# A change to a kernel

A Trainium2 kernel in Tile. Each change is traced through the code before it is run; then its result is given, and at the end why.

## The inputs

From the reference program:

~~~python
kernel_name = 'mk_recurrent_d1_jaxref_r4_487fc5'
def setup_inputs(seed: int=0):
    np.random.seed(seed)
    _w = jnp.asarray
    def _L0_attn_setup():
        import jax, jax.numpy as jnp
        import numpy as np
        HIDDEN = 512
        KEY = 512
        EPS = 1e-05
        key = jax.random.key(seed)
        k1, k2, k3 = jax.random.split(key, 3)
        B, S = (4, 512)
        x = jax.random.normal(k1, (B, S, HIDDEN), dtype=jnp.float32)
        bq = 1.0 / np.sqrt(HIDDEN)
        qkv = jax.random.uniform(k2, (HIDDEN, KEY * 3), minval=-bq, maxval=bq, dtype=jnp.float32)
        bo = 1.0 / np.sqrt(KEY)
        o_proj = jax.random.uniform(k3, (KEY, HIDDEN), minval=-bo, maxval=bo, dtype=jnp.float32)
        gamma = jnp.ones((HIDDEN,), dtype=jnp.float32)
        beta = jnp.zeros((HIDDEN,), dtype=jnp.float32)
        return {'x': x, 'qkv': qkv, 'o_proj': o_proj, 'gamma': gamma, 'beta': beta}
    _L0_attn_in = _L0_attn_setup()
    def _L0_ffn_setup():
        import jax, jax.numpy as jnp
        import numpy as np
        E, TOP_K, D, H = (8, 2, 512, 352)
        B, S = (2, 512)
        key = jax.random.key(seed)
        ks = jax.random.split(key, 8)
        x = jax.random.normal(ks[0], (B, S, D), dtype=jnp.float32)
        gate_w = jax.random.normal(ks[1], (E, D), dtype=jnp.float32) * (1.0 / np.sqrt(D))
        gate_b = jax.random.normal(ks[2], (E,), dtype=jnp.float32) * 0.01
        bias = jnp.zeros((E,), dtype=jnp.float32)
        w1 = jax.random.normal(ks[3], (E, H, D), dtype=jnp.float32) * (1.0 / np.sqrt(D))
        b1 = jax.random.normal(ks[4], (E, H), dtype=jnp.float32) * 0.01
        w2 = jax.random.normal(ks[5], (E, D, H), dtype=jnp.float32) * (1.0 / np.sqrt(H))
        b2 = jax.random.normal(ks[6], (E, D), dtype=jnp.float32) * 0.01
        return {'x': x, 'gate_w': gate_w, 'gate_b': gate_b, 'bias': bias, 'w1': w1, 'b1': b1, 'w2': w2, 'b2': b2}
    _L0_ffn_in = _L0_ffn_setup()
    _d = {'L0_attn_x': _L0_attn_in['x'], 'L0_attn_qkv': _L0_attn_in['qkv'], 'L0_attn_o_proj': _L0_attn_in['o_proj'], 'L0_attn_gamma': _L0_attn_in['gamma'], 'L0_attn_beta': _L0_attn_in['beta'], 'L0_ffn_gate_w': _L0_ffn_in['gate_w'], 'L0_ffn_gate_b': _L0_ffn_in['gate_b'], 'L0_ffn_bias': _L0_ffn_in['bias'], 'L0_ffn_w1': _L0_ffn_in['w1'], 'L0_ffn_b1': _L0_ffn_in['b1'], 'L0_ffn_w2': _L0_ffn_in['w2'], 'L0_ffn_b2': _L0_ffn_in['b2']}
    _x0 = _d['L0_attn_x']
    _d['L0_attn_x'] = jax.random.normal(jax.random.fold_in(jax.random.key(seed), 1), (2, 2048, 512), dtype=_x0.dtype)
    del _x0
    return _d
~~~

## The kernel

This version passes the check below. Parts that the changes do not touch are left out, as marked.

~~~python
import math
from contextlib import ExitStack
import concourse.bass as bass
import concourse.tile as tile
from concourse import mybir
from concourse.bass import ts
from concourse.masks import make_identity
from concourse._compat import with_exitstack
F32 = mybir.dt.float32
BF16 = mybir.dt.bfloat16
I32 = mybir.dt.int32
U16 = mybir.dt.uint16
AF = mybir.ActivationFunctionType
ALU = mybir.AluOpType
AX = mybir.AxisListType
PSUM = bass.MemoryType.PSUM
DRAM = bass.MemoryType.DRAM
P = 128
EPS = 1e-5
HUGE = 3.0e38
@with_exitstack
def gated_attention_moe(
# ... lines 23 to 37 left out
):
    nc = tc.nc
    B, S, D = x.shape
    E, _, H = w1_t.shape
    KEY = o_proj.shape[0]
    NT = B * S // P
    BT = 4
    TB = BT * P
    NB = NT // BT
    NBB = S // TB
    ND = D // P
    NK = KEY // P
    HCH = [(h, min(P, H - h)) for h in range(0, H, P)]
    NH = len(HCH)
    HL = HCH[-1][1]
    HALF = P // 2
    FULL = -((E * (P - 1) - 2 * NT * P) // P)
    NS = -(-((2 * NT * P + E * (HALF - 1)) // HALF) // 2)
    NSP = NS + NS % 2
    NJ = FULL + 2 * (NS - FULL)
    assert HL < P and HL % 32 == 0 and D == 512 and TB == 512
    xb = x.rearrange("b (n p) d -> p (b n) d", p=P)
    ob = out.rearrange("b (n p) d -> p (b n) d", p=P)
    dram = ctx.enter_context(tc.tile_pool(name="dram", bufs=1, space=DRAM))
    ZW = 2 * D + 32
    zu_d = dram.tile([NT * P, ZW], U16, name="zu_d")
    y_d = dram.tile([NS * P, D], F32, name="y_d")
    kt_d = [dram.tile([P, ND, TB], F32, name=f"kt_d{b}") for b in range(NB)]
    qt_d = [dram.tile([P, ND, TB], F32, name=f"qt_d{b}") for b in range(NB)]
    v_d = [dram.tile([P, BT, D], F32, name=f"v_d{b}") for b in range(NB)]
    zu_rows = zu_d.rearrange("(n p) d -> p n d", p=P)
    y_rows = y_d.rearrange("(n p) d -> p n d", p=P)
    const = ctx.enter_context(tc.tile_pool(name="const", bufs=1))
    ident = const.tile([P, P], F32, name="ident")
    make_identity(nc, ident)
    gam = const.tile([P, ND], F32, name="gam")
    bet = const.tile([P, ND], F32, name="bet")
    posi = [const.tile([P, NT], I32, name=f"posi{k}") for k in range(2)]
    share = [const.tile([P, 1, NT], F32, name=f"share{k}") for k in range(2)]
    toki = const.tile([P, NSP], I32, name="toki")
    eidi = const.tile([P, NJ], I32, name="eidi")
    b1sel = const.tile([P, NH, NJ], F32, name="b1sel")
    xscale = const.tile([P, NT], F32, name="xscale")
    xshift = const.tile([P, NT], F32, name="xshift")
    def rstd_of(pool, v, n, tag):
        def small(t):
            return pool.tile([P, BT, n], F32, name=f"{t}_{tag}", tag=f"{t}_{tag}")
# ... lines 85 to 96 left out
    w1p = wp.enter_context(tc.tile_pool(name="w1p", bufs=1))
    w1 = w1p.tile([P, E, ND, H], F32, name="w1")
    stage_a = ExitStack()
    right = lambda st, **k: st.enter_context(tc.tile_pool(side="right", **k))
    psum = lambda st, **k: st.enter_context(tc.tile_pool(space=PSUM, **k))
# ... lines 102 to 105 left out
    wqk = mp.tile([P, ND, D], F32, name="wqk")
    wvo = mp.tile([P, ND, D], F32, name="wvo")
# ... lines 108 to 115 left out
    zus = [zup.tile([P, ZW], U16, name=f"zu_{i}", tag=f"zu_{i}", bufs=1) for i in range(BT)]
# ... lines 117 to 119 left out
    def load(b):
        xt = xp.tile([P, BT, D], F32, name=f"x_{b}", tag="x")
        for t in range(BT):
            nc.sync.dma_start(out=xt[:, t, :], in_=xb[:, b * BT + t, :])
        xin[b] = xt
    GW = P // ND
    gw = const.tile([P, ND, GW], F32, name="gw")
    nc.vector.memset(gw, 0.0)
    b1s = const.tile([P, NH, E], F32, name="b1s")
    nc.vector.memset(b1s, 0.0)
    gb = const.tile([P, E, 1], F32, name="gb")
    gbias = const.tile([P, E, 1], F32, name="gbias")
    def load_small():
        nc.sync.dma_start(out=gam, in_=gamma)
        nc.sync.dma_start(out=bet, in_=beta)
        nc.sync.dma_start(out=gw[:, :, :E], in_=gate_wt.rearrange("(c p) e -> p c e", p=P))
        for c, (h0, hn) in enumerate(HCH):
            nc.sync.dma_start(out=b1s[:hn, c, :], in_=b1_t[h0 : h0 + hn, :])
        nc.sync.dma_start(out=gb[:, :, 0], in_=gate_b.to_broadcast([P, E]))
        nc.sync.dma_start(out=gbias[:, :, 0], in_=gate_bias.to_broadcast([P, E]))
    def load_w1(e):
        nc.sync.dma_start(
            out=w1[:, e, :, :], in_=w1_t[e].rearrange("(c p) h -> p c h", p=P)
        )
    fold_st = ExitStack()
    raw = right(fold_st, name="raw", bufs=1)
    srcs = [qkv_t[i * KEY : (i + 1) * KEY, :] for i in range(3)] + [o_proj]
    parts = [raw.tile([P, NK, D], F32, name=f"w_{i}", tag=f"w_{i}") for i in range(4)]
    def load_raw(c, pair):
        for i, queue in zip(pair, (nc.sync, nc.scalar)):
            queue.dma_start(out=parts[i][:, c, :], in_=srcs[i][ts(c, P), :])
    def fold(dst, lhs, rhs, scale):
        pws = [ps_p.tile([P, D], F32, name=f"pw_{r}", tag="pp") for r in range(ND)]
        for c in range(NK):
            for r in range(ND):
                nc.tensor.matmul(
                    pws[r], lhsT=lhs[:, c, ts(r, P)], rhs=rhs[:, c, :],
                    start=(c == 0), stop=(c == NK - 1),
                )
        for r in range(ND):
            nc.scalar.mul(dst[:, r, :], pws[r], scale)
    sc = const.tile([P, E, NT], F32, name="sc")
    kts, zts, ratios, zs_of, zuts, pgs = {}, {}, {}, {}, {}, {}
    BY_TE = 1
    def norm(b):
        xt = xin.pop(b)
        mv = sm.tile([P, BT, 2], F32, name=f"mv_{b}", tag="mv")
        for t in range(BT):
            st = sm.tile([P, 6], F32, name=f"st_{b}_{t}", tag="st")
            nc.vector.bn_stats(st, xt[:, t, :])
            nc.vector.bn_aggr(mv[:, t, :], st)
        va = sm.tile([P, BT, 2], F32, name=f"va_{b}", tag="va")
# ... lines 172 to 175 left out
        rs = rstd_of(sm, va, 2, "a")
        zs = []
        for t in range(BT):
            z = zp.tile([P, D], F32, name=f"z_{b}_{t}", tag="z")
# ... lines 180 to 183 left out
        ratio = sm.tile([P, BT, 1], F32, name=f"ratio_{b}", tag="ratio", bufs=4)
# ... lines 185 to 191 left out
        for t in range(BT):
# ... lines 193 to 198 left out
            if b >= BY_TE:
                zuT = zup.tile([P, 2 * ND, P], U16, name=f"zuT_{b}_{t}", tag="zuT", bufs=BT + 2)
# ... lines 201 to 206 left out
    def keys(b):
        zs = zs_of.pop(b)
        zT = ztp.tile([P, ND, TB], F32, name=f"zT_{b}", tag="zT")
        kT = kp.tile([P, ND, TB], F32, name=f"kT_{b}", tag="kT")
        if b < BY_TE:
            for c in range(ND):
                pt = ps_t.tile([P, TB], F32, name=f"pz_{b}_{c}", tag="pt")
# ... lines 214 to 229 left out
    def score(b):
        zT = zts.pop(b)
        pg = ps_g.tile([P, TB], F32, name=f"pg_{b}", tag="pg")
        for c in range(ND):
            nc.tensor.matmul(
                pg[c * GW : (c + 1) * GW, :], lhsT=gw[:, c, :], rhs=zT[:, c, :],
                start=True, stop=True,
            )
        pgs[b] = pg
    def sum_scores(b):
        part = zp.tile([P, TB], F32, name=f"part_{b}", tag="part", bufs=1)
        nc.scalar.copy(part, pgs.pop(b))
        pgs[b] = part
    def keep_scores(b):
        part, ratio = pgs.pop(b), ratios.pop(b)
        pgt = ps_g.tile([P, BT, ND, GW], F32, name=f"pgt_{b}", tag="pgt")
# ... lines 246 to 249 left out
        sums = sm.tile([P, E, BT], F32, name=f"sums_{b}", tag="sums")
# ... lines 251 to 257 left out
    def unit(b, u):
        kT = kts[b]
        po = ps_p.tile([P, TB], F32, name=f"pj_{b}_{u}", tag="pp")
# ... lines 261 to 272 left out
        o = stg.tile([P, TB], F32, name=f"j_{b}_{u}", tag="stg")
        nc.scalar.copy(o, po)
        nc.scalar.dma_start(out=(qt_d if u < ND else v_d)[b][:, r, :], in_=o)
    GROUP = 8
    def route():
        with ExitStack() as rt:
            rp = rt.enter_context(tc.tile_pool(name="rp", bufs=1))
            hot = rt.enter_context(tc.tile_pool(name="hot", bufs=2))
            ps_r = psum(rt, name="ps_r", bufs=1)
            G = [P, E, NT]
            rank = rp.tile(G, F32, name="rank")
            for e in range(E):
                nc.gpsimd.memset(rank[:, e, :], float(E - e))
            tri = rp.tile([P, P], BF16, name="tri")
# ... lines 287 to 291 left out
            ones_b = rp.tile([P, P], BF16, name="ones_b")
            nc.gpsimd.memset(ones_b, 1.0)
            ones = rp.tile([P, E * NT], F32, name="ones")
            nc.gpsimd.memset(ones, 1.0)
            def counting(name, n, step=1, cm=0, dt=F32):
                i = rp.tile([P, n], I32, name=f"{name}_i")
                nc.gpsimd.iota(i, pattern=[[step, n]], base=0, channel_multiplier=cm)
                f = rp.tile([P, n], dt, name=name)
                nc.vector.tensor_copy(f, i)
                return f
            full = counting("full", NT, step=P)
            half_i = rp.tile([P, NJ], I32, name="half_i")
# ... lines 304 to 307 left out
            half = rp.tile([P, NJ], F32, name="half")
# ... lines 309 to 313 left out
            nc.vector.tensor_tensor(sc, sc, gbias.to_broadcast(G), ALU.add)
            def over_e(dst, src, op):
                nc.vector.tensor_reduce(dst, src.rearrange("p e t -> p t e"), AX.X, op)
            def best(scores, k):
                m = rp.tile([P, 1, NT], F32, name=f"m{k}")
                over_e(m[:, 0, :], scores, ALU.max)
                oh = rp.tile(G, F32, name=f"oh{k}")
                nc.vector.tensor_tensor(oh, scores, m.to_broadcast(G), ALU.is_equal)
                nc.vector.tensor_tensor(oh, oh, rank, ALU.mult)
                w = rp.tile([P, 1, NT], F32, name=f"w{k}")
                over_e(w[:, 0, :], oh, ALU.max)
                nc.vector.tensor_tensor(oh, oh, w.to_broadcast(G), ALU.is_equal)
                return m, oh
            m1, oh1 = best(sc, 1)
            sc2 = rp.tile(G, F32, name="sc2")
# ... lines 329 to 332 left out
            ex = rp.tile([P, 1, NT], F32, name="ex")
# ... lines 334 to 338 left out
            chosen = rp.tile(G, BF16, name="chosen")
# ... lines 340 to 342 left out
            cum = ps_r.tile([P, E * NT], F32, name="cum")
            nc.tensor.matmul(cum, lhsT=tri, rhs=flat, start=True, stop=True)
            tot_p = ps_r.tile([P, E * NT], F32, name="tot_p")
            nc.tensor.matmul(tot_p, lhsT=ones_b, rhs=flat, start=True, stop=True)
            tot = rp.tile([P, E * NT], F32, name="tot")
            nc.vector.tensor_copy(tot, tot_p)
            incl = rp.tile(G, F32, name="incl")
# ... lines 350 to 352 left out
            excl = rp.tile(G, F32, name="excl")
# ... lines 354 to 356 left out
            count = rp.tile([P, E, 1], F32, name="count")
# ... lines 358 to 360 left out
            short = rp.tile([P, E, 1], F32, name="short")
            nc.vector.tensor_scalar(short, count, 1.0 - P, None, ALU.add)
            more = rp.tile([P, E, NT], F32, name="more")
# ... lines 364 to 366 left out
            halves = rp.tile([P, 2, E, 1], F32, name="halves")
            nc.vector.tensor_reduce(halves[:, 0, :, 0], more, AX.X, ALU.add)
            nc.vector.tensor_scalar(halves[:, 0], halves[:, 0], 2.0, None, ALU.mult)
            rest = rp.tile([P, E, 1], F32, name="rest")
# ... lines 371 to 377 left out
            behind = rp.tile([P, 2, E, 1], F32, name="behind")
# ... lines 379 to 382 left out
            first = rp.tile([P, 2, E, 1], F32, name="first")
            nc.vector.tensor_tensor(first, behind, halves, ALU.subtract)
            shift = rp.tile([P, E, 1], F32, name="shift")
# ... lines 386 to 388 left out
            end = rp.tile([P, E, 1], F32, name="end")
            nc.vector.tensor_scalar(end, behind[:, 0], float(HALF), None, ALU.mult)
            jump = rp.tile([P, E, 1], F32, name="jump")
            nc.vector.scalar_tensor_tensor(
                jump, first[:, 1], float(HALF), end, ALU.mult, ALU.subtract
            )
            nc.vector.tensor_tensor(
# ... lines 396 to 401 left out
            inv_p = ps_r.tile([P, 2, NSP], F32, name="inv_p")
            yield 4
            groups = []
            def invert():
                at, which, k, t0 = groups.pop()
                for i in range(GROUP):
                    nc.tensor.matmul(
                        inv_p, lhsT=at[:, i, :], rhs=which[:, i, :, :],
                        start=(k == 0 and t0 + i == 0), stop=(k == 1 and t0 + i == NT - 1),
                    )
            for k, oh in enumerate((oh1, oh2)):
                nc.vector.tensor_tensor(oh, oh, excl, ALU.mult)
                pos = rp.tile([P, NT], F32, name=f"pos{k}")
                over_e(pos, oh, ALU.add)
                nc.vector.tensor_copy(posi[k], pos)
                parts_i = rp.tile([P, 2, NT], I32, name=f"parts_i{k}")
# ... lines 418 to 421 left out
                part = rp.tile([P, 2, NT], BF16, name=f"part{k}")
                nc.vector.tensor_copy(part, parts_i)
                for t0 in range(0, NT, GROUP):
                    def along(v, n):
                        return v[:, t0 : t0 + GROUP].unsqueeze(2).to_broadcast([P, GROUP, n])
                    at = hot.tile([P, GROUP, P], BF16, name=f"at_{k}_{t0}", tag="at")
                    nc.vector.tensor_tensor(
# ... lines 429 to 431 left out
                    mine = hot.tile([P, GROUP, NSP], BF16, name=f"mine_{k}_{t0}", tag="mine")
# ... lines 433 to 436 left out
                    which = hot.tile([P, GROUP, 2, NSP], BF16, name=f"which_{k}_{t0}", tag="which")
                    for i in range(2):
                        nc.vector.tensor_tensor(
                            which[:, :, i, :], mine, along(tok[i], NSP), ALU.mult
                        )
                    groups.append((at, which, k, t0))
                    yield 1
                    invert()
            yield 1
            inv = rp.tile([P, 2, NSP], F32, name="inv")
            nc.vector.tensor_copy(inv, inv_p)
            tokf = rp.tile([P, NSP], F32, name="tokf")
# ... lines 449 to 454 left out
            GS = [P, E, NJ]
            ge = rp.tile(GS, F32, name="ge")
            begun = []
            for k in range(2):
                nc.vector.tensor_tensor(
                    ge, half.unsqueeze(1).to_broadcast(GS), first[:, k].to_broadcast(GS), ALU.is_ge
                )
                n = rp.tile([P, NJ], F32, name=f"begun{k}")
                over_e(n, ge, ALU.add)
                begun.append(n)
            eid = rp.tile([P, NJ], F32, name="eid")
            nc.vector.scalar_tensor_tensor(eid, begun[1], 0.0, begun[0], ALU.is_equal, ALU.mult)
# ... lines 467 to 471 left out
            for c in range(NH):
                for e in range(E):
                    if e == 0:
                        nc.vector.tensor_scalar(
                            b1sel[:, c, :], ge[:, e, :], b1s[:, c, e : e + 1], None, ALU.mult
                        )
                    else:
                        nc.vector.scalar_tensor_tensor(
                            b1sel[:, c, :], ge[:, e, :], b1s[:, c, e : e + 1], b1sel[:, c, :],
                            ALU.mult, ALU.add,
                        )
    def both(b):
        score(b)
        sum_scores(b)
    units = [(b, u) for b in range(NB) for u in range(2 * ND)]
    between = {}
    def put(i, f, *args):
        between.setdefault(i, []).append((f, args))
    STEP = 6
    ROUTE = 22
    LAST = len(units) - ROUTE - 1
    put(1, keep_scores, 0)
    for b in range(1, NB):
        at = LAST - 5 - STEP * (NB - 1 - b) if b > 1 else 1
        put(at, keys, b)
        put(at + 3, both, b)
# ... lines 498 to 518 left out
    for i in range(LAST + 1):
        unit(*units.pop(0))
        for f, args in between.pop(i, []):
            f(*args)
    norm_a.close()
    w2p = wp.enter_context(tc.tile_pool(name="w2p", bufs=1, reuse_waits="tile"))
    w2 = w2p.tile([P, E, NH, D], F32, name="w2")
    full_rows = (NH - 1) * P
    def load_w2(e):
        nc.sync.dma_start(
            out=w2[:, e, : NH - 1, :],
            in_=w2_t[e, :full_rows, :].rearrange("(c p) d -> p c d", p=P),
        )
        nc.sync.dma_start(out=w2[:HL, e, NH - 1, :], in_=w2_t[e, full_rows:, :])
        nc.sync.dma_start(out=w2[HL : HL + 1, e, NH - 1, :], in_=b2[e : e + 1, :])
    st = ExitStack()
    xsp = st.enter_context(tc.tile_pool(name="xsp", bufs=6))
    xss = {}
    FIRST = 5
    def gather(i):
        xs = xsp.tile([P, ZW], U16, name=f"xs_{i}", tag="xs")
        nc.gpsimd.indirect_dma_start(
            out=xs, out_offset=None, in_=zu_d,
            in_offset=bass.IndirectOffsetOnAxis(ap=toki[:, i : i + 1], axis=0),
        )
        xss[i] = xs
    w2_left = list(range(E))
    done = LAST
    for n in route():
        for _ in range(n):
            unit(*units.pop(0))
            done += 1
            for f, args in between.pop(done, []):
                f(*args)
            if not between and w2_left:
                load_w2(w2_left.pop(0))
    att = ctx.enter_context(ExitStack())
    aks, aqs, avs = {}, {}, {}
    def fetch(store, pool, src, name, tag):
        def part(b, c):
            if c == 0:
                store[b] = pool().tile([P, src[b].shape[1], src[b].shape[2]], F32, name=f"{name}_{b}", tag=tag)
            nc.sync.dma_start(out=store[b][:, c, :], in_=src[b][:, c, :])
        return part
    def fetch_q(n, c):
        b, t = divmod(seq[2 * n] // 2, BT // 2)
        if c == 0:
            aqs[seq[2 * n] // 2] = qp2.tile([P, ND, 2 * P], F32, name=f"q2_{n}", tag="qT")
        half = slice(c * ND // 2, (c + 1) * ND // 2)
        nc.sync.dma_start(
            out=aqs[seq[2 * n] // 2][:, half, :], in_=qt_d[b][:, half, ts(t, 2 * P)]
        )
    assert B == 2 and NBB == 4
    seq = [t for t in reversed(range(NBB * BT))]
    seq += [NBB * BT + t for t in (8, 9, 0, 1, 10, 11, 2, 3, 4, 5, 6, 7, 12, 13, 14, 15)]
    assert all(seq[s] // 2 == seq[s + 1] // 2 for s in range(0, NT, 2))
    fetch_k = fetch(aks, lambda: kp2, kt_d, "k2", "kT")
    fetch_v = fetch(avs, lambda: vp, v_d, "v2", "v")
    NQ = 4
    early = [(fetch_k, b, c) for b in range(NBB) for c in range(ND)]
    early += [(fetch_q, n, c) for n in range(NQ) for c in range(2)]
    NHU = 4
    DOWN = 3
    xtp = st.enter_context(tc.tile_pool(name="xtp", bufs=2))
    hp = st.enter_context(tc.tile_pool(name="hp", bufs=2))
    yp = st.enter_context(tc.tile_pool(name="yp", bufs=3))
    htp = st.enter_context(tc.tile_pool(name="htp", bufs=1))
    hus = []
    for i in range(NHU):
        hu = htp.tile([P, 2, NH * P], U16, name=f"hu_{i}", tag=f"hu_{i}")
        nc.gpsimd.memset(hu[:, :, H:], 0)
        nc.gpsimd.memset(hu[:, 1, H : H + 1], 0x3F80)
        hus.append(hu)
    xhs, xts, phs, huTs, hts, experts = {}, {}, {}, {}, {}, {}
    def turn(i):
        xh = xtp.tile([P, 2 * ND, P], U16, name=f"xhT_{i}", tag="xhT", bufs=3)
        nc.sync.dma_start_transpose(out=xh, in_=xss[i][:, : 2 * D])
        xhs[i] = xh
    def join(i):
        xT = xtp.tile([P, ND, P], F32, name=f"xT_{i}", tag="xT")
        nc.vector.tensor_copy(
            xT.bitcast(U16).rearrange("p c (t h) -> p c t h", h=2),
            xhs.pop(i).rearrange("p (h c) t -> p c t h", h=2),
        )
        xts[i] = xT
    def places(i):
        if i < FULL:
            return [(slice(0, P), i)]
        return [(slice(k * HALF, (k + 1) * HALF), 2 * i - FULL + k) for k in range(2)]
    def expert(j, engine):
        return nc.values_load(
            eidi[0:1, j : j + 1], engines=[engine], min_val=0, max_val=E - 1,
            skip_runtime_bounds_check_because="a sum of E comparisons, the first of them true, less one",
        )
    def copy_w1(i):
        if i >= FULL:
            ev = expert(places(i)[1][1], mybir.EngineType.Activation)
            nc.scalar.copy(w1c, w1[:, bass.ds(ev, 1), :, :].rearrange("p o c h -> p (o c) h"))
    def copy_w2(i):
        if i >= FULL:
            ev = expert(places(i)[1][1], mybir.EngineType.DVE)
            for rows, c in ((P, slice(0, NH - 1)), (HL + 1, slice(NH - 1, NH))):
                nc.vector.tensor_copy(
                    w2c[:rows, c, :],
                    w2[:rows, bass.ds(ev, 1), c, :].rearrange("p o c d -> p (o c) d"),
                )
    def up(i):
        ev = experts[i] = expert(places(i)[0][1], mybir.EngineType.PE)
        xT = xts.pop(i)
        ph = ps_a.tile([P, TB], F32, name=f"ph_{i}", tag="a")[:, :H]
        for c in range(ND):
            rhs = [w1[:, bass.ds(ev, 1), c, :].rearrange("p o h -> p (o h)")]
            rhs += [w1c[:, c, :] for _ in places(i)[1:]]
            for k, (at, _) in enumerate(places(i)):
                nc.tensor.matmul(
                    ph[at, :], lhsT=xT[:, c, at], rhs=rhs[k],
                    start=(c == 0), stop=(c == ND - 1),
                )
        phs[i] = ph
    def turn_h(i):
        h = hp.tile([P, H], F32, name=f"h_{i}", tag="h")
        nc.scalar.mul(h, phs.pop(i), xss.pop(i)[:, 2 * D : 2 * D + 2].bitcast(F32))
        hu = hus[i % NHU]
        nc.gpsimd.tensor_copy(
            hu[:, :, :H], h.bitcast(U16).rearrange("p (d h) -> p h d", h=2)
        )
        huT = hp.tile([P, 2 * NH, P], U16, name=f"huT_{i}", tag="huT", bufs=3)
        nc.sync.dma_start_transpose(out=huT, in_=hu.rearrange("p h d -> p (h d)"))
        huTs[i] = huT
    def join_h(i):
        ht = hp.tile([P, NH, P], F32, name=f"ht_{i}", tag="ht", bufs=3)
        nc.vector.tensor_copy(
            ht.bitcast(U16).rearrange("p c (t h) -> p c t h", h=2),
            huTs.pop(i).rearrange("p (h c) t -> p c t h", h=2),
        )
        for c, (h0, hn) in enumerate(HCH):
            for at, j in places(i):
                nc.scalar.activation(
                    ht[:hn, c, at], ht[:hn, c, at], AF.Silu, bias=b1sel[:hn, c, j : j + 1]
                )
        hts[i] = ht
    def down(i):
        ht = hts.pop(i)
        ev = experts.pop(i)
        py = ps_b.tile([P, D], F32, name=f"py_{i}", tag="b")
        for c, (_, hn) in enumerate(HCH):
            k = hn + 1 if c == NH - 1 else hn
            rhs = [w2[:k, bass.ds(ev, 1), c, :].rearrange("p o d -> p (o d)")]
            rhs += [w2c[:k, c, :] for _ in places(i)[1:]]
            for n, (at, _) in enumerate(places(i)):
                nc.tensor.matmul(
                    py[at, :], lhsT=ht[:k, c, at], rhs=rhs[n],
                    start=(c == 0), stop=(c == NH - 1),
                )
        pys[i] = py
    def keep_y(i):
        y = yp.tile([P, D], F32, name=f"y_{i}", tag="y")
        nc.vector.tensor_copy(y, pys.pop(i))
        nc.sync.dma_start(out=y_rows[:, i, :], in_=y)
    pys = {}
    def experts_step(i):
        def at(f, k):
            if 0 <= i + k < NS:
                f(i + k)
# ... lines 683 to 692 left out
        at(down, -DOWN)
    widths, scored, halves, turned, sums, gates, outs = {}, {}, {}, {}, {}, {}, {}
    OUT = 4
    def place(s):
        b, t = divmod(seq[s], BT)
        return b, t, b - b % NBB
    def chunk_scores(s, j):
        b, t, first = place(s)
        w = widths[s][j]
        ps = ps_a.tile([P, TB], F32, name=f"ps_{s}_{j}", tag="a")
        for c in range(ND):
            nc.tensor.matmul(
                ps[:, :w], lhsT=aqs[seq[s] // 2][:, c, ts(t % 2, P)], rhs=aks[first + j][:, c, :w],
                start=(c == 0), stop=(c == ND - 1),
            )
        if first + j == b:
            nc.vector.tensor_tensor(ps[:, w - P : w], ps[:, w - P : w], keep, ALU.min)
        nc.vector.tensor_reduce(scored[s][0][:, j : j + 1], ps[:, :w], AX.X, ALU.max)
        scored[s][2].append(ps)
    def begin_scores(s):
        b, t, first = place(s)
        widths[s] = [TB] * (b - first) + [(t + 1) * P]
        mx = sm.tile([P, NBB], F32, name=f"mx_{s}", tag="mx")
        nm = sm.tile([P, 1], F32, name=f"nm_{s}", tag="nm")
        scored[s] = mx, nm, []
    def end_scores(s):
        mx, nm, _ = scored[s]
        nc.vector.tensor_reduce(nm, mx[:, : len(widths[s])], AX.X, ALU.max, negate=True)
    for i in range(-5, 0):
        experts_step(i)
        for _ in range(min(2, len(units) - 1) if i < -1 else len(units)):
            unit(*units.pop(0))
    stage_a.close()
    kp2 = right(att, name="kp2", bufs=NBB)
    qp2 = right(att, name="qp2", bufs=NQ)
    ps_b = psum(att, name="ps_b", bufs=2)
    ps_a = psum(att, name="ps_a", bufs=6)
    sm = right(att, name="sm2", bufs=4)
    wcp = right(st, name="wcp", bufs=1)
    w1c = wcp.tile([P, ND, H], F32, name="w1c")
    w2c = wcp.tile([P, NH, D], F32, name="w2c")
    keep = sm.tile([P, P], F32, name="keep", tag="keep", bufs=1)
# ... lines 735 to 739 left out
    for i in range(NS):
        experts_step(i)
        if i >= 8 and i % 2 == 0 and early:
            f, b, c = early.pop(0)
            f(b, c)
    begin_scores(0)
    for j in range(len(widths[0])):
        chunk_scores(0, j)
    for i in range(NS, NS + DOWN + 2):
# ... lines 749 to 751 left out
    st.close()
    wp.close()
    left = lambda **k: att.enter_context(tc.tile_pool(reuse_waits="tile", **k))
    pp = left(name="pp", bufs=4)
    php = left(name="php", bufs=4)
    tp = left(name="tp", bufs=2 * NBB)
    vp = left(name="vp2", bufs=NBB + 1)
    op = left(name="op", bufs=4)
    def exponentials(s):
        _, nm, chunks = scored.pop(s)
        rs = sm.tile([P, NBB], F32, name=f"rs_{s}", tag="rs")
        sums[s], halves[s], turned[s] = rs, [], []
        for j, w in enumerate(widths[s]):
            pr = pp.tile([P, TB], F32, name=f"pr_{s}_{j}", tag="pr")
            nc.scalar.activation(
                pr[:, :w], chunks[j][:, :w], AF.Exp, bias=nm, accum_out=rs[:, j : j + 1]
            )
            pu = php.tile([P, 2 * TB], U16, name=f"pu_{s}_{j}", tag="pu")
            nc.gpsimd.tensor_copy(
                pu[:, : 2 * w].rearrange("p (h d) -> p h d", h=2),
                pr[:, :w].bitcast(U16).rearrange("p (d h) -> p h d", h=2),
            )
            puT = php.tile([P, 2 * BT, P], U16, name=f"puT_{s}_{j}", tag="puT", bufs=6)
            nc.sync.dma_start_transpose(out=puT[:, : 2 * w // P, :], in_=pu[:, : 2 * w])
            halves[s].append(puT)
    def join_p(s, j):
        w = widths[s][j]
        pT = tp.tile([P, TB], F32, name=f"pT_{s}_{j}", tag="pT")
        nc.vector.tensor_copy(
            pT[:, :w].bitcast(U16).rearrange("p (i t h) -> p i t h", t=P, h=2),
            halves[s][j][:, : 2 * w // P, :].rearrange("p (h i) t -> p i t h", h=2),
        )
        turned[s].append(pT)
    def values(s):
        first = place(s)[2]
        po = ps_b.tile([P, D], F32, name=f"po_{s}", tag="b")
        pairs = [(j, i) for j, w in enumerate(widths[s]) for i in range(w // P)]
        for k, (j, i) in enumerate(pairs):
            nc.tensor.matmul(
                po, lhsT=turned[s][j][:, ts(i, P)], rhs=avs[first + j][:, i, :],
                start=(k == 0), stop=(k == len(pairs) - 1),
            )
        outs[s] = po
    def divisor(s):
        ri = sm.tile([P, 1], F32, name=f"ri_{s}", tag="ri")
        nc.vector.tensor_reduce(ri, sums[s][:, : len(widths[s])], AX.X, ALU.add)
        nc.vector.reciprocal(ri, ri)
        sums[s] = ri
    def fetch_inputs(s):
        n = seq[s]
        xt = op.tile([P, D], F32, name=f"xo_{s}", tag="xo", bufs=6)
        nc.sync.dma_start(out=xt, in_=xb[:, n, :])
        gates[s] = [xt]
    rows = {}
    def gather_y(s):
        n = seq[s]
        for k in range(2):
            y = op.tile([P, D], F32, name=f"yg{k}_{s}", tag=f"yg{k}")
            nc.gpsimd.indirect_dma_start(
                out=y, out_offset=None, in_=y_d,
                in_offset=bass.IndirectOffsetOnAxis(ap=posi[k][:, n : n + 1], axis=0),
            )
            rows[s, k] = y
    def gate(s):
        g = op.tile([P, 2, D], F32, name=f"g_{s}", tag="g", bufs=4)
        for i in range(2):
            w = [share[k][:, 0, seq[s + i] : seq[s + i] + 1] for k in range(2)]
            nc.vector.tensor_scalar(g[:, i, :], rows.pop((s + i, 0)), w[0], None, ALU.mult)
            nc.vector.scalar_tensor_tensor(
                g[:, i, :], rows.pop((s + i, 1)), w[1], g[:, i, :], ALU.mult, ALU.add
            )
            gates[s + i].append(g[:, i, :])
        nc.scalar.activation(g, g, AF.Silu)
    def attended(s):
        o = op.tile([P, D], F32, name=f"o_{s}", tag="o", bufs=3)
        n = seq[s]
        nc.scalar.activation(
            o, outs[s], AF.Identity, scale=sums[s], bias=xshift[:, n : n + 1]
        )
        nc.vector.scalar_tensor_tensor(
            o, gates[s][0], xscale[:, n : n + 1], o, ALU.mult, ALU.add
        )
        outs[s] = o
    def emit(s):
        xt, g = gates.pop(s)
        o = outs.pop(s)
        nc.gpsimd.tensor_tensor(o, o, g, ALU.mult)
        nc.gpsimd.tensor_tensor(o, o, xt, ALU.add)
        nc.sync.dma_start(out=ob[:, seq[s], :], in_=o)
    AHEAD = range(NT - 2, NT)
    def make_ahead(s):
        xt, g = gates[s]
        n = seq[s]
        w = op.tile([P, D], F32, name=f"w_{s}", tag="w", bufs=2)
        nc.vector.tensor_scalar(w, g, xscale[:, n : n + 1], 1.0, ALU.mult, ALU.add)
        nc.vector.tensor_tensor(xt, xt, w, ALU.mult)
        nc.vector.scalar_tensor_tensor(
            xt, g, xshift[:, n : n + 1], xt, ALU.mult, ALU.add
        )
    def emit_ahead(s):
        xt, g = gates.pop(s)
        o = op.tile([P, D], F32, name=f"o_{s}", tag="o", bufs=3)
        nc.vector.scalar_tensor_tensor(o, outs.pop(s), sums[s], g, ALU.mult, ALU.mult)
        nc.vector.tensor_tensor(o, o, xt, ALU.add)
        nc.sync.dma_start(out=ob[:, seq[s], :], in_=o)
    K = NBB
    parts_b = [(0, fetch_v, 0), (1, fetch_v, 1), (1, fetch_v, 2), (2, fetch_v, 3),
               (3, fetch_v, K + 2), (4, fetch_k, K + 2), (7, fetch_v, K + 1), (8, fetch_k, K + 1),
               (11, fetch_v, K), (12, fetch_k, K), (15, fetch_v, K + 3), (16, fetch_k, K + 3)]
    parts_b = [(s, f, b, c) for s, f, b in parts_b for c in range(ND)]
    parts_b += [(2 * n - 5, fetch_q, n, c) for n in range(NQ, NT // 2) for c in range(2)]
    parts_b.sort(key=lambda part: part[0])
    def fetch_parts(s, most):
        while parts_b and most and parts_b[0][0] <= s:
            _, f, b, c = parts_b.pop(0)
            f(b, c)
            most -= 1
    for s in range(NT + OUT + 2):
        if s < NT and s:
            begin_scores(s)
        if s < 3:
            fetch_parts(s, 2 * ND)
        for k in range(NT):
            if s == (NT - 5 if k in AHEAD else k + 1):
                fetch_inputs(k)
        if 0 <= s - 3 < NT:
            (emit_ahead if s - 3 in AHEAD else attended)(s - 3)
        if 0 <= s - OUT < NT and s - OUT not in AHEAD:
            emit(s - OUT)
        late = s - 1 if 0 <= s - 1 < NT else None
        joins = list(range(len(widths[late]))) if late is not None else []
        if s < NT:
            for j in range(len(widths[s])):
                if s:
                    chunk_scores(s, j)
                if joins:
                    join_p(late, joins.pop(0))
        for j in joins:
            join_p(late, j)
        if 0 <= s - 1 < NT:
            divisor(s - 1)
        if s < NT:
            if s:
                end_scores(s)
            exponentials(s)
            fetch_parts(s, 4)
        for k in range(0, NT, 2):
            if s == (k - 1 if k in AHEAD else k + 3):
                gate(k)
        for k in range(0, NT, 2):
            if s == (k - 3 if k in AHEAD else k + 1):
                gather_y(k)
                gather_y(k + 1)
        for k in AHEAD:
            if s == min(k, NT - 2):
                make_ahead(k)
        if 0 <= s - 2 < NT:
            values(s - 2)
    att.close()
def _layouts(i):
    import numpy as np
    a = {k: np.asarray(v) for k, v in i.items()}
    cols = lambda v: v.reshape(-1, P).T
    laid = {
        "x": a["L0_attn_x"],
        "qkv_t": a["L0_attn_qkv"].T,
        "o_proj": a["L0_attn_o_proj"],
        "gamma": cols(a["L0_attn_gamma"]),
        "beta": cols(a["L0_attn_beta"]),
        "gate_wt": a["L0_ffn_gate_w"].T,
        "gate_b": a["L0_ffn_gate_b"][None],
        "gate_bias": a["L0_ffn_bias"][None],
        "w1_t": a["L0_ffn_w1"].transpose(0, 2, 1),
        "b1_t": a["L0_ffn_b1"].T,
        "w2_t": a["L0_ffn_w2"].transpose(0, 2, 1),
        "b2": a["L0_ffn_b2"],
    }
    return {k: np.ascontiguousarray(v) for k, v in laid.items()}
def kernel(**inputs):
    import concourse.bacc as _bacc
# ... lines 932 to 934 left out
    for name, a in _layouts(inputs).items():
        arrays[f"in_{name}_dram"] = a
        args.append(
            nc.dram_tensor(
                f"in_{name}_dram", a.shape, mybir.dt.from_np(a.dtype), kind="ExternalInput"
            ).ap()
        )
    shape = arrays["in_x_dram"].shape
    args.append(nc.dram_tensor("out_0_dram", shape, F32, kind="ExternalOutput").ap())
    with tile.TileContext(nc) as tc:
        gated_attention_moe(tc, *args)
    r = _run(nc, [arrays], core_ids=[0])
    return r.results[0]["out_0_dram"]
~~~

## The check

Each version is built for the chip and then run in the instruction-level simulator with its race detector on. The run must end, and the outputs must be finite and agree with the reference within bounds. A version can fail by a data race, a semaphore race, a deadlock, NaN or inf, wrong values, a read of memory that it has not written, or a refusal by the build. The simulator fills memory that was never written with NaN and refuses most reads of bytes that still belong to an earlier tile. Tile gives a tile its slot at its first write; tiles of one tag take their slots in the order in which the code first writes them, while other ready work may be reordered; a deadlock over slots is found when the kernel is built.

## Change 1, to the kernel above

~~~diff
--- before.py
+++ after.py
@@ -570,11 +570,11 @@
         )
     assert B == 2 and NBB == 4
     seq = [t for t in reversed(range(NBB * BT))]
-    seq += [NBB * BT + t for t in (8, 9, 0, 1, 10, 11, 2, 3, 4, 5, 6, 7, 12, 13, 14, 15)]
+    seq += [NBB * BT + t for t in (6, 7, 0, 1, 4, 5, 2, 3, 8, 9, 10, 11, 12, 13, 14, 15)]
     assert all(seq[s] // 2 == seq[s + 1] // 2 for s in range(0, NT, 2))
     fetch_k = fetch(aks, lambda: kp2, kt_d, "k2", "kT")
     fetch_v = fetch(avs, lambda: vp, v_d, "v2", "v")
-    NQ = 4
+    NQ = 3
     early = [(fetch_k, b, c) for b in range(NBB) for c in range(ND)]
     early += [(fetch_q, n, c) for n in range(NQ) for c in range(2)]
     NHU = 4
@@ -725,8 +725,8 @@
     stage_a.close()
     kp2 = right(att, name="kp2", bufs=NBB)
     qp2 = right(att, name="qp2", bufs=NQ)
-    ps_b = psum(att, name="ps_b", bufs=2)
-    ps_a = psum(att, name="ps_a", bufs=6)
+    ps_b = psum(att, name="ps_b", bufs=3)
+    ps_a = psum(att, name="ps_a", bufs=5)
     sm = right(att, name="sm2", bufs=4)
     wcp = right(st, name="wcp", bufs=1)
     w1c = wcp.tile([P, ND, H], F32, name="w1c")
@@ -752,15 +752,16 @@
     st.close()
     wp.close()
     left = lambda **k: att.enter_context(tc.tile_pool(reuse_waits="tile", **k))
-    pp = left(name="pp", bufs=4)
-    php = left(name="php", bufs=4)
-    tp = left(name="tp", bufs=2 * NBB)
-    vp = left(name="vp2", bufs=NBB + 1)
-    op = left(name="op", bufs=4)
+    pp = left(name="pp", bufs=3)
+    php = left(name="php", bufs=3)
+    tp = left(name="tp", bufs=3)
+    vp = left(name="vp2", bufs=NBB)
+    cp = left(name="cp", bufs=1)
+    op = left(name="op", bufs=2)
     def exponentials(s):
         _, nm, chunks = scored.pop(s)
         rs = sm.tile([P, NBB], F32, name=f"rs_{s}", tag="rs")
-        sums[s], halves[s], turned[s] = rs, [], []
+        sums[s], halves[s] = rs, []
         for j, w in enumerate(widths[s]):
             pr = pp.tile([P, TB], F32, name=f"pr_{s}_{j}", tag="pr")
             nc.scalar.activation(
@@ -771,27 +772,118 @@
                 pu[:, : 2 * w].rearrange("p (h d) -> p h d", h=2),
                 pr[:, :w].bitcast(U16).rearrange("p (d h) -> p h d", h=2),
             )
-            puT = php.tile([P, 2 * BT, P], U16, name=f"puT_{s}_{j}", tag="puT", bufs=6)
+            puT = php.tile([P, 2 * BT, P], U16, name=f"puT_{s}_{j}", tag="puT", bufs=5)
             nc.sync.dma_start_transpose(out=puT[:, : 2 * w // P, :], in_=pu[:, : 2 * w])
             halves[s].append(puT)
     def join_p(s, j):
         w = widths[s][j]
-        pT = tp.tile([P, TB], F32, name=f"pT_{s}_{j}", tag="pT")
+        if j == 0:
+            turned[s] = tp.tile([P, NBB * TB], F32, name=f"pT_{s}", tag="pT")
         nc.vector.tensor_copy(
-            pT[:, :w].bitcast(U16).rearrange("p (i t h) -> p i t h", t=P, h=2),
+            turned[s][:, j * TB : j * TB + w].bitcast(U16).rearrange("p (i t h) -> p i t h", t=P, h=2),
             halves[s][j][:, : 2 * w // P, :].rearrange("p (h i) t -> p i t h", h=2),
         )
-        turned[s].append(pT)
     def values(s):
+        po = ps_b.tile([P, D], F32, name=f"po_{s}", tag="b")
+        product(po, s, 0, place_keys(s), slice(0, D))
+        outs[s] = po
+    def place_keys(s):
+        return place(s)[1] + 1 + (place(s)[0] - place(s)[2]) * BT
+    def product(dst, s, k0, k1, cols, start=True):
         first = place(s)[2]
-        po = ps_b.tile([P, D], F32, name=f"po_{s}", tag="b")
-        pairs = [(j, i) for j, w in enumerate(widths[s]) for i in range(w // P)]
-        for k, (j, i) in enumerate(pairs):
+        for k in range(k0, k1):
             nc.tensor.matmul(
-                po, lhsT=turned[s][j][:, ts(i, P)], rhs=avs[first + j][:, i, :],
-                start=(k == 0), stop=(k == len(pairs) - 1),
-            )
-        outs[s] = po
+                dst, lhsT=turned[s][:, ts(k, P)], rhs=avs[first + k // BT][:, k % BT, cols],
+                start=(start and k == k0), stop=(k == k1 - 1),
+            )
+    LO, HI = slice(0, D // 2), slice(D // 2, D)
+    FAST = (0, 1, 2, 3, 12, 13, 14, 15)
+    avts, combos, seven = {}, {}, {}
+    def combine_v(b):
+        n = 1 if b % NBB == NBB - 1 else 2
+        v = avs[b].rearrange("p (i h) d -> p i h d", h=2)[:, :n]
+        t = cp.tile([P, n, 4, D // 2], F32, name=f"vT_{b}", tag=f"vT{n}", bufs=(1 if n == 1 else NBB - 1))
+        t1, t2, t3, t4 = (t[:, :, i, :] for i in range(4))
+        b11, b12, b21, b22 = (v[:, :, h, c] for h in range(2) for c in (LO, HI))
+        nc.vector.tensor_tensor(t1, b12, b11, ALU.subtract)
+        nc.vector.tensor_tensor(t2, b22, t1, ALU.subtract)
+        nc.vector.tensor_tensor(t3, b22, b12, ALU.subtract)
+        nc.vector.tensor_tensor(t4, b21, t2, ALU.subtract)
+        avts[b] = t
+    def combine_p(s):
+        m = min(place_keys(s), place_keys(s + 1)) // 2
+        assert m < 2 * NBB
+        a1, a2 = (
+            turned[s + i][:, : 2 * m * P].rearrange("p (k h q) -> p k h q", h=2, q=P)
+            for i in range(2)
+        )
+        a11, a12, a21, a22 = a1[:, :, 0], a1[:, :, 1], a2[:, :, 0], a2[:, :, 1]
+        s1, s2, s4 = (
+            cp.tile([P, 2 * NBB - 1, P], F32, name=f"s{i}_{s}", tag=f"s{i}")[:, :m] for i in (1, 2, 4)
+        )
+        nc.vector.tensor_tensor(s1, a21, a22, ALU.add)
+        nc.vector.tensor_tensor(a21, a11, a21, ALU.subtract)
+        nc.vector.tensor_tensor(s2, s1, a11, ALU.subtract)
+        nc.vector.tensor_tensor(s4, a12, s2, ALU.subtract)
+        combos[s] = m, a11, a12, a22, s1, s2, a21, s4
+    def chain(dst, a, v, stop=True):
+        n = a.shape[1]
+        for k in range(n):
+            nc.tensor.matmul(
+                dst, lhsT=a[:, k], rhs=v(k), start=(k == 0), stop=(stop and k == n - 1)
+            )
+    def vt(s, i):
+        return lambda k: avts[place(s)[2] + k // 2][:, k % 2, i, :]
+    def raw(s, half, cols):
+        return lambda k: avs[place(s)[2] + k // 2][:, 2 * (k % 2) + half, cols]
+    def bank(s, name):
+        return ps_b.tile([P, D], F32, name=f"{name}_{s}", tag="b")
+    def half_d(s, name):
+        return cp.tile([P, D // 2], F32, name=f"{name}_{s}", tag=name)
+    def add(out, a, b):
+        nc.vector.tensor_tensor(out, a, b, ALU.add)
+    def values_first(s):
+        p16, u2 = bank(s, "p16"), half_d(s, "u2")
+        chain(p16[:, LO], combos[s][1], raw(s, 0, LO))
+        nc.scalar.copy(u2, p16[:, LO])
+        seven[s] = p16, u2
+    def values_begin(s):
+        _, _, _, _, _, s2, s3, _ = combos[s]
+        p16, u2 = seven[s]
+        p75, o1, u3 = bank(s, "p75"), op.tile([P, D], F32, name=f"o_{s}", tag="o", bufs=4), half_d(s, "u3")
+        chain(p75[:, LO], s3, vt(s, 2))
+        chain(p16[:, HI], s2, vt(s, 1))
+        nc.scalar.copy(o1[:, LO], u2)
+        add(u2, p16[:, HI], u2)
+        add(u3, p75[:, LO], u2)
+        seven[s] = p75, u2, u3, o1
+    def values_end(s):
+        m, _, a12, a22, s1, _, _, s4 = combos.pop(s)
+        p75, u2, u3, o1 = seven.pop(s)
+        o2 = op.tile([P, D], F32, name=f"o_{s + 1}", tag="o", bufs=4)
+        k1, k2 = place_keys(s), place_keys(s + 1)
+        chain(p75[:, HI], s1, vt(s, 0))
+        add(o2[:, HI], p75[:, HI], u3)
+        add(u2, p75[:, HI], u2)
+        p24 = bank(s, "p24")
+        chain(p24[:, LO], a12, raw(s, 1, LO), stop=False)
+        product(p24[:, LO], s, 2 * m, k1, LO, start=False)
+        add(o1[:, LO], p24[:, LO], o1[:, LO])
+        chain(p24[:, HI], a22, vt(s, 3), stop=False)
+        product(p24[:, HI], s + 1, 2 * m, k2, LO, start=False)
+        add(o2[:, LO], p24[:, HI], u3)
+        p03 = bank(s, "p03")
+        product(p03[:, LO], s + 1, 2 * m, k2, HI)
+        add(o2[:, HI], p03[:, LO], o2[:, HI])
+        if s + 1 in AHEAD:
+            emit_ahead(s + 1, o2, slice(0, D))
+            emit_ahead(s, o1, LO)
+        chain(p03[:, HI], s4, raw(s, 1, HI), stop=False)
+        product(p03[:, HI], s, 2 * m, k1, HI, start=False)
+        add(o1[:, HI], p03[:, HI], u2)
+        if s in AHEAD:
+            emit_ahead(s, o1, HI)
+        outs[s], outs[s + 1] = o1, o2
     def divisor(s):
         ri = sm.tile([P, 1], F32, name=f"ri_{s}", tag="ri")
         nc.vector.tensor_reduce(ri, sums[s][:, : len(widths[s])], AX.X, ALU.add)
@@ -799,7 +891,7 @@
         sums[s] = ri
     def fetch_inputs(s):
         n = seq[s]
-        xt = op.tile([P, D], F32, name=f"xo_{s}", tag="xo", bufs=6)
+        xt = op.tile([P, D], F32, name=f"xo_{s}", tag="xo", bufs=5)
         nc.sync.dma_start(out=xt, in_=xb[:, n, :])
         gates[s] = [xt]
     rows = {}
@@ -813,7 +905,7 @@
             )
             rows[s, k] = y
     def gate(s):
-        g = op.tile([P, 2, D], F32, name=f"g_{s}", tag="g", bufs=4)
+        g = op.tile([P, 2, D], F32, name=f"g_{s}", tag="g", bufs=2)
         for i in range(2):
             w = [share[k][:, 0, seq[s + i] : seq[s + i] + 1] for k in range(2)]
             nc.vector.tensor_scalar(g[:, i, :], rows.pop((s + i, 0)), w[0], None, ALU.mult)
@@ -823,8 +915,8 @@
             gates[s + i].append(g[:, i, :])
         nc.scalar.activation(g, g, AF.Silu)
     def attended(s):
-        o = op.tile([P, D], F32, name=f"o_{s}", tag="o", bufs=3)
         n = seq[s]
+        o = outs[s] if s // 2 in FAST else op.tile([P, D], F32, name=f"o_{s}", tag="o", bufs=4)
         nc.scalar.activation(
             o, outs[s], AF.Identity, scale=sums[s], bias=xshift[:, n : n + 1]
         )
@@ -842,44 +934,55 @@
     def make_ahead(s):
         xt, g = gates[s]
         n = seq[s]
-        w = op.tile([P, D], F32, name=f"w_{s}", tag="w", bufs=2)
+        w = op.tile([P, D], F32, name=f"w_{s}", tag="w", bufs=1)
         nc.vector.tensor_scalar(w, g, xscale[:, n : n + 1], 1.0, ALU.mult, ALU.add)
         nc.vector.tensor_tensor(xt, xt, w, ALU.mult)
         nc.vector.scalar_tensor_tensor(
             xt, g, xshift[:, n : n + 1], xt, ALU.mult, ALU.add
         )
-    def emit_ahead(s):
-        xt, g = gates.pop(s)
-        o = op.tile([P, D], F32, name=f"o_{s}", tag="o", bufs=3)
-        nc.vector.scalar_tensor_tensor(o, outs.pop(s), sums[s], g, ALU.mult, ALU.mult)
-        nc.vector.tensor_tensor(o, o, xt, ALU.add)
-        nc.sync.dma_start(out=ob[:, seq[s], :], in_=o)
+    def emit_ahead(s, o, cols):
+        xt, g = gates[s]
+        nc.vector.scalar_tensor_tensor(
+            o[:, cols], o[:, cols], sums[s], g[:, cols], ALU.mult, ALU.mult
+        )
+        add(o[:, cols], o[:, cols], xt[:, cols])
+        nc.sync.dma_start(out=ob[:, seq[s], cols], in_=o[:, cols])
     K = NBB
-    parts_b = [(0, fetch_v, 0), (1, fetch_v, 1), (1, fetch_v, 2), (2, fetch_v, 3),
-               (3, fetch_v, K + 2), (4, fetch_k, K + 2), (7, fetch_v, K + 1), (8, fetch_k, K + 1),
-               (11, fetch_v, K), (12, fetch_k, K), (15, fetch_v, K + 3), (16, fetch_k, K + 3)]
+    parts_b = [(0, fetch_v, 0), (0, fetch_v, 1), (1, fetch_v, 2), (1, fetch_v, 3),
+               (4, fetch_k, K), (6, fetch_v, K), (8, fetch_k, K + 1), (10, fetch_v, K + 1),
+               (12, fetch_k, K + 2), (14, fetch_v, K + 2), (16, fetch_k, K + 3), (18, fetch_v, K + 3)]
     parts_b = [(s, f, b, c) for s, f, b in parts_b for c in range(ND)]
-    parts_b += [(2 * n - 5, fetch_q, n, c) for n in range(NQ, NT // 2) for c in range(2)]
+    parts_b += [(2 * n - 2 * NQ + 2, fetch_q, n, c) for n in range(NQ, NT // 2) for c in range(2)]
     parts_b.sort(key=lambda part: part[0])
+    combine = {1: [0, 1], 2: [2, 3], 21: [K], 22: [K + 1], 23: [K + 2], 25: [K + 3]}
     def fetch_parts(s, most):
         while parts_b and most and parts_b[0][0] <= s:
             _, f, b, c = parts_b.pop(0)
             f(b, c)
             most -= 1
     for s in range(NT + OUT + 2):
+        fast = s // 2 - 1 in FAST
         if s < NT and s:
             begin_scores(s)
-        if s < 3:
+        if s < 2:
             fetch_parts(s, 2 * ND)
         for k in range(NT):
-            if s == (NT - 5 if k in AHEAD else k + 1):
+            if s == (NT if k in AHEAD else k + 2 if k // 2 in FAST else k + 1):
                 fetch_inputs(k)
-        if 0 <= s - 3 < NT:
-            (emit_ahead if s - 3 in AHEAD else attended)(s - 3)
-        if 0 <= s - OUT < NT and s - OUT not in AHEAD:
-            emit(s - OUT)
+        for k in range(NT):
+            if k not in AHEAD:
+                wait = 4 - k % 2 if k // 2 in FAST else 3
+                if s == k + wait:
+                    attended(k)
+                if s == k + wait + 1:
+                    emit(k)
         late = s - 1 if 0 <= s - 1 < NT else None
         joins = list(range(len(widths[late]))) if late is not None else []
+        if fast and s % 2 == 0:
+            for j in joins:
+                join_p(late, j)
+            joins = []
+            combine_p(s - 2)
         if s < NT:
             for j in range(len(widths[s])):
                 if s:
@@ -888,6 +991,8 @@
                     join_p(late, joins.pop(0))
         for j in joins:
             join_p(late, j)
+        for b in combine.get(s, []):
+            combine_v(b)
         if 0 <= s - 1 < NT:
             divisor(s - 1)
         if s < NT:
@@ -896,16 +1001,25 @@
             exponentials(s)
             fetch_parts(s, 4)
         for k in range(0, NT, 2):
-            if s == (k - 1 if k in AHEAD else k + 3):
+            if s == (k + 2 if k in AHEAD else k + 3):
                 gate(k)
         for k in range(0, NT, 2):
-            if s == (k - 3 if k in AHEAD else k + 1):
+            if s == k + 1:
                 gather_y(k)
                 gather_y(k + 1)
-        for k in AHEAD:
-            if s == min(k, NT - 2):
+        if s == NT:
+            for k in AHEAD:
                 make_ahead(k)
-        if 0 <= s - 2 < NT:
+        if fast:
+            if s == NT - 1:
+                values_begin(s - 3)
+            if s % 2:
+                values_end(s - 3)
+            else:
+                values_first(s - 2)
+                if s != NT - 2:
+                    values_begin(s - 2)
+        elif 0 <= s - 2 < NT:
             values(s - 2)
     att.close()
 def _layouts(i):
~~~

### Trace

1. Hunks in order.
 - `seq`: second batch becomes 6,7,0,1,4,5,2,3,8..15. `NQ` goes 4 to 3 (slots of `qT`, and the length of `early`).
 - PSUM: `ps_b` 2 to 3 banks, `ps_a` 6 to 5.
 - Pools: `pp` 3, `php` 3 (`puT` 5), `tp` 3, `vp` 4, new `cp`, `op` 2.
 - `join_p`: one 2048-column `pT` per tile.
 - `product`, `combine_v`, `combine_p`, `chain`, `values_first`/`begin`/`end`: a seven-product block multiply for pairs in `FAST`.
 - Tag depths: `xo` 5, `g` 2, `o` 4, `w` 1; `emit_ahead` works by columns.
 - New `parts_b`, the `combine` table, and a rescheduled main loop.

2. Algebra. `b11, b12, b21, b22` come from h outer, column half inner: even key block LO, HI, then odd LO, HI. T1=b12-b11, T2=b22-T1, T3=b22-b12, t4=b21-T2. S1=a21+a22, the stored a21 becomes a11-a21 (S3), S2=S1-a11, S4=a12-S2. The outputs are:
 - o1 LO: a11·b11 + a12·b21.
 - u2: a11·b11 + S2·T2; u3 adds S3·T3.
 - o2 HI: u3 + S1·T1, the C22 form.
 - o1 HI: u2 + S1·T1 + S4·b22, the C12 form.
 - o2 LO: u3 + a22·t4, where t4 has the opposite sign of the usual T4, so plus is right.

 The `combos` tuple is m,a11,a12,a22,s1,s2,s3,s4, and both unpackings have eight places in that order. `o1[:, LO]` is copied from `u2` before `u2` is overwritten.

3. Leftover keys. Pair 0 holds tiles 15 and 14, with 16 and 15 keys, so m=7: `product` covers 14..15 for s and 14 for s+1. Pair 12 (tiles 8, 9) has 9 and 10 keys, m=4: block 8, then 8 and 9. Neither is empty, so every `stop=False` chain gets its stop. The in-place S3 touches only keys below 2m, while leftovers read from 2m up. For b=3, `combine_v` makes n=1; the largest k is 6, giving b=3, k%2=0, which is inside. `2 * m` never exceeds the keys written by `join_p`.

4. PSUM bits. Does `start` on a HI half harm LO? The Trainium skill (PSUM) says a first matmul clears the bits, not the data, of the whole bank.
 - `p16` LO is copied out before HI starts; `p75` LO is read by `add(u3, ...)` before `values_end`.
 - `p24` LO and `p03` LO groups are finished and read before their HI chains.
 - No two groups are open together. Tile orders two engines in one bank within a tile, so disjoint columns do not collide.

5. `ps_b`, 3 slots: p16_0 and p75_0 at s=2; p24_0 at s=3; p03_0 takes p16's slot, last read in `values_begin`. At s=30 only `values_first(28)` runs; at s=31 begin and end follow, with p16_28 freed in begin. At s=32 and 33 the same happens for 30. At s=34, 16 is not in `FAST` and 32 is out of range. Banks total 3+5=8.

6. `ps_a`, 5 slots: chunk tiles of s take four, and chunk 1 of s+1 waits for the exp of s. That exp needs `nm`, a `pr` slot (freed by GpSimd), a `pu` slot (freed by the transpose) and a `puT` slot (freed by joins of s-1, all before `exponentials(s)`). Every wait points backward. `experts_step` is partly left out; the printed `turn_h` frees a `ph` tile without needing a chunk tile.

7. Last: 31 at s=32 needs 28, finished at s=31. `combine_p(0)` at s=2 follows all of `join_p(1)`. s1, s2, s4 with one slot each: `combine_p(2)` at s=4 comes after `values_end(0)`. `u2`, `u3` likewise.

8. K fetches: K at s=4 needs a slot; aks[3] was last read at s=3. K+1 at 8 (aks[2] ends 7), K+2 at 12, K+3 at 16 follow the same pattern. First uses: s=16 (tiles 6, 7) wants K and K+1; s=24 wants K+2; s=28 wants K+3. V: avs[3] is last read in `values_end(2)`, s=5, and K is fetched at 6; avs[2] ends 9, fetch 10; avs[1] ends 13, fetch 14; avs[0] ends 17, fetch 18. All are before their reads.

9. Queries: pair n has key 2n-4. s=2 issues n=3, whose slot's pair 0 ended at s=1. With four pieces a step, n=4 slips to s=5 behind K, needed at 8; n=6 comes at 9, needed at 12; n=11 is out by 19, needed at 22. `early` has 16+6=22 entries; NS=68 gives 30 pops at i=8..66, so it empties.

10. `combine_v`: b=0,1 at s=1 (fetched at s=0, 8 pieces), b=2,3 at s=2, before `values_begin(0)`. Tag vT2 has three slots, used until s=9, reused at 21..23; vT1 at 25. First second-batch use is s=26, and K+3's is s=32.

11. Epilogue slots.
 - `o`, 4: o_0 s=2, o_1 s=3, o_2 s=4, o_3 s=5, o_4 s=6 after `emit(0)` at s=5. End: o_28, o_29 at 31, o_30 at 32, o_31 at 33.
 - `ri`, 4: ri_4 at s=5; ri_0 is last read by `attended(0)` at s=4.
 - `xo`, 5: at s=9 tiles 4,5,6,7,8 are live, exactly five; tile 9 at s=10 follows `emit(4)`. At s=11 tiles 6..10 make five again.
 - `yg`, 2: `gate(0)` at s=3 precedes `gather_y(2)`. `g`, 2: g_2 at s=5 comes after `emit(1)`.

12. Last pair: `fetch_inputs` 30 and 31 at s=32, `gather_y` at 31, `gate(30)` at 32, then `make_ahead`. `values_end(30)` at 33 calls `emit_ahead(31)` with both halves of o2 written, o1 LO after its final add, and o1 HI last. `sums[31]` comes from `divisor(31)` at s=32. The rest take `attended` at k+3 or k+4, emit one later; fast pairs get `outs` at k+3 for even k, before s=k+4.

13. Space, bytes per partition.
 - Left: pp 6144, php 6144+10240, tp 24576, vp 32768; cp 24576+4096+10752+2048=41472; op 10240+8192+8192+8192+2048=36864. Sum 158208.
 - Right: 32768+12288+about 1024=46080. const is about 4608.
 - Total about 208896, against about 208 KiB usable (224 less 16 KiB, per the Trainium skill's SBUF page). It fits by about 4 KiB, and the weight pools are closed by `wp.close()`.

14. Names: `def raw` rebinds the old pool name after `parts` was built, so it is harmless. Rounding: exponentials are at most 1 and sums at least 1, so the extra fp32 subtractions cost little.

15. Weighing: no fault was met. The riskiest access is the in-place a21 together with the three-deep `turned`; it is closed by `values_end(s - 3)` coming before the next even step's `join_p`. What is left is the tight SBUF total. The forecast is a pass.

Verdict before the run: it passes the check (chance of passing: 84 in 100).

### Result

The version passed the check. It also gave the right result on a Trainium2 chip.

## Why change 1 passed

A near version deadlocked:

~~~text
DeadlockException: Deadlock detected!
Tile yg0_30_6488 (needed by I-6491, InstDMACopy from kernel.py::895) is waiting for a slot of tag 'yg0' of pool 'op' (bufs=2); all of that tag's slots are held by yg0_26_6472, yg0_27_6480.
Tile pr_28_3_6601 (needed by I-6602, InstActivation from kernel.py::767) is waiting for a slot of tag 'pr' of pool 'pp' (bufs=3); all of that tag's slots are held by pr_28_0_6583, pr_28_1_6589, pr_28_2_6595.
If the tiles on a line above must be live at the same time, raise bufs= for their tag or give some of them another tag.
  line 1055, in kernel: with tile.TileContext(nc) as tc:
~~~

From that version to this one (the hunks that bear on the fault; 4 others are left out):

~~~diff
--- before.py
+++ after.py
@@ -827,55 +827,62 @@
         nc.vector.tensor_tensor(s4, a12, s2, ALU.subtract)
         combos[s] = m, a11, a12, a22, s1, s2, a21, s4
+    def chain(dst, a, v, stop=True):
+        n = a.shape[1]
+        for k in range(n):
+            nc.tensor.matmul(
+                dst, lhsT=a[:, k], rhs=v(k), start=(k == 0), stop=(stop and k == n - 1)
+            )
+    def vt(s, i):
+        return lambda k: avts[place(s)[2] + k // 2][:, k % 2, i, :]
+    def raw(s, half, cols):
+        return lambda k: avs[place(s)[2] + k // 2][:, 2 * (k % 2) + half, cols]
+    def bank(s, name):
+        return ps_b.tile([P, D], F32, name=f"{name}_{s}", tag="b")
+    def half_d(s, name):
+        return cp.tile([P, D // 2], F32, name=f"{name}_{s}", tag=name)
+    def add(out, a, b):
+        nc.vector.tensor_tensor(out, a, b, ALU.add)
+    def values_first(s):
+        p16, u2 = bank(s, "p16"), half_d(s, "u2")
+        chain(p16[:, LO], combos[s][1], raw(s, 0, LO))
+        nc.scalar.copy(u2, p16[:, LO])
+        seven[s] = p16, u2
     def values_begin(s):
-        m, a11, _, _, _, s2, s3, _ = combos[s]
-        first = place(s)[2]
-        ab = ps_b.tile([P, D], F32, name=f"ab_{s}", tag="b")
-        cd = ps_b.tile([P, D], F32, name=f"cd_{s}", tag="b")
-        def chain(dst, a, v):
-            for k in range(m):
-                nc.tensor.matmul(dst, lhsT=a[:, k], rhs=v(k), start=(k == 0), stop=(k == m - 1))
-        def vt(i):
-            return lambda k: avts[first + k // 2][:, k % 2, i, :]
-        chain(ab[:, LO], a11, lambda k: avs[first + k // 2][:, 2 * (k % 2), LO])
-        u2 = cp.tile([P, D // 2], F32, name=f"u2_{s}", tag="u2")
-        nc.scalar.copy(u2, ab[:, LO])
-        chain(cd[:, LO], s3, vt(2))
-        chain(ab[:, HI], s2, vt(1))
-        nc.vector.tensor_tensor(u2, ab[:, HI], u2, ALU.add)
-        u3 = cp.tile([P, D // 2], F32, name=f"u3_{s}", tag="u3")
-        nc.vector.tensor_tensor(u3, cd[:, LO], u2, ALU.add)
-        seven[s] = ab, cd, u2, u3, vt
+        _, _, _, _, _, s2, s3, _ = combos[s]
+        p16, u2 = seven[s]
+        p75, o1, u3 = bank(s, "p75"), op.tile([P, D], F32, name=f"o_{s}", tag="o", bufs=4), half_d(s, "u3")
+        chain(p75[:, LO], s3, vt(s, 2))
+        chain(p16[:, HI], s2, vt(s, 1))
+        nc.scalar.copy(o1[:, LO], u2)
+        add(u2, p16[:, HI], u2)
+        add(u3, p75[:, LO], u2)
+        seven[s] = p75, u2, u3, o1
     def values_end(s):
         m, _, a12, a22, s1, _, _, s4 = combos.pop(s)
-        ab, cd, u2, u3, vt = seven.pop(s)
-        first = place(s)[2]
+        p75, u2, u3, o1 = seven.pop(s)
+        o2 = op.tile([P, D], F32, name=f"o_{s + 1}", tag="o", bufs=4)
         k1, k2 = place_keys(s), place_keys(s + 1)
-        o1, o2 = (
-            op.tile([P, D], F32, name=f"o_{s + i}", tag="o", bufs=4) for i in range(2)
-        )
-        def chain(dst, a, v, start, stop):
-            for k in range(m):
-                nc.tensor.matmul(
-                    dst, lhsT=a[:, k], rhs=v(k), start=(start and k == 0), stop=(stop and k == m - 1)
-                )
-        chain(cd[:, HI], s1, vt(0), True, True)
-        nc.vector.tensor_tensor(o2[:, HI], cd[:, HI], u3, ALU.add)
-        chain(ab[:, LO], a12, lambda k: avs[first + k // 2][:, 2 * (k % 2) + 1, LO], False, False)
-        product(ab[:, LO], s, 2 * m, k1, LO, start=False)
-        chain(cd[:, LO], a22, vt(3), False, False)
-        product(cd[:, LO], s + 1, 2 * m, k2, LO, start=False)
-        nc.vector.tensor_tensor(o2[:, LO], cd[:, LO], u2, ALU.add)
-        rest = ps_b.tile([P, D], F32, name=f"rest_{s}", tag="b")
-        product(rest[:, LO], s + 1, 2 * m, k2, HI)
-        nc.vector.tensor_tensor(o2[:, HI], rest[:, LO], o2[:, HI], ALU.add)
+        chain(p75[:, HI], s1, vt(s, 0))
+        add(o2[:, HI], p75[:, HI], u3)
+        add(u2, p75[:, HI], u2)
+        p24 = bank(s, "p24")
+        chain(p24[:, LO], a12, raw(s, 1, LO), stop=False)
+        product(p24[:, LO], s, 2 * m, k1, LO, start=False)
+        add(o1[:, LO], p24[:, LO], o1[:, LO])
+        chain(p24[:, HI], a22, vt(s, 3), stop=False)
+        product(p24[:, HI], s + 1, 2 * m, k2, LO, start=False)
+        add(o2[:, LO], p24[:, HI], u3)
+        p03 = bank(s, "p03")
+        product(p03[:, LO], s + 1, 2 * m, k2, HI)
+        add(o2[:, HI], p03[:, LO], o2[:, HI])
         if s + 1 in AHEAD:
-            emit_ahead(s + 1, o2, o2, slice(0, D))
-            emit_ahead(s, o1, ab, LO)
-        chain(cd[:, HI], s4, lambda k: avs[first + k // 2][:, 2 * (k % 2) + 1, HI], False, False)
-        product(cd[:, HI], s, 2 * m, k1, HI, start=False)
-        nc.vector.tensor_tensor(o1[:, HI], cd[:, HI], u2, ALU.add)
+            emit_ahead(s + 1, o2, slice(0, D))
+            emit_ahead(s, o1, LO)
+        chain(p03[:, HI], s4, raw(s, 1, HI), stop=False)
+        product(p03[:, HI], s, 2 * m, k1, HI, start=False)
+        add(o1[:, HI], p03[:, HI], u2)
         if s in AHEAD:
-            emit_ahead(s, o1, o1, HI)
-        outs[s], outs[s + 1] = (o1, ab), (o2, o2)
+            emit_ahead(s, o1, HI)
+        outs[s], outs[s + 1] = o1, o2
     def divisor(s):
         ri = sm.tile([P, 1], F32, name=f"ri_{s}", tag="ri")
@@ -1001,12 +1002,12 @@
             fetch_parts(s, 4)
         for k in range(0, NT, 2):
-            if s == (k - 1 if k in AHEAD else k + 3):
+            if s == (k + 2 if k in AHEAD else k + 3):
                 gate(k)
         for k in range(0, NT, 2):
-            if s == (k - 3 if k in AHEAD else k + 1):
+            if s == k + 1:
                 gather_y(k)
                 gather_y(k + 1)
-        for k in AHEAD:
-            if s == min(k, NT - 2):
+        if s == NT:
+            for k in AHEAD:
                 make_ahead(k)
         if fast:
~~~

The easiest place to break was the tail's use of `yg0`, cut from four slots to two. This version gathers every pair at `s == k + 1` and gates it at `k + 3`, the last pair at `k + 2`. At s=31 the gate loop runs `gate(28)` before the gather loop reaches `gather_y(30)`, so two slots suffice.

The near version used `k - 3 if k in AHEAD`, so `gather_y(30)` came at s=27, just after `gather_y(26)` and `gather_y(27)`. Their reader `gate(26)` comes at s=29. The message shows exactly that: `yg0_30` waits while `yg0_26` and `yg0_27` hold both slots. Likely the Pool copies that free `pr_28_0` to `pr_28_2` stood behind that gather, so `pr_28_3` never got a slot, and score work then blocked ahead of `gate(26)`.

The starting kernel gathered at s=27 too, but `op` had `bufs=4`: 26, 27, 30 and 31 fit. The rule comes from the message and the code.

The near version also resumed `ab[:, LO]` with `start=False` after `ab[:, HI]` had started. By the Trainium skill (PSUM), that start clears the whole bank's bits, so the sum would be overwritten; not run. Here `u2` is copied out and fresh banks are used.

The trace in hindsight. The forecast was right. One sentence of step 5 is off, without harm: "At s=32 and 33 the same happens for 30". The special case is only for s=30 and 31; at s=32 both `values_first(30)` and `values_begin(30)` run, and only `values_end(30)` runs at s=33. 

Step 4 closed the PSUM risk properly. Step 11 closed `yg` on the opening pair only ("`gate(0)` at s=3 precedes `gather_y(2)`"). Step 12 gave the tail times, "`gather_y` at 31, `gate(30)` at 32", without naming `gate(28)` at s=31, which frees the two slots. The place where the near version stuck was therefore only half examined.

The pass settles the fit, the three-deep `turned` and the rounding doubt for these inputs. Step 6 leaned partly on the left-out `experts_step`.

To carry over. When a tag's slots are cut in a software-pipelined loop under `manual_schedule`, check the special-cased last tiles as well as the first: each early write must come after the reader that frees its slot if that reader depends on work queued behind the write, and Pool work queued behind it may free other tags.
